# A change to a kernel

A Trainium2 kernel in raw Bass. Each change is traced through the code before it is run; then its result is given, and at the end why.

## The inputs

The reference program's inputs, by name, type and shape:

~~~text
L0_attn_x: float32 [8, 1024, 128]
L0_attn_W_in: float32 [512, 128]
L0_attn_conv_w: float32 [256, 4]
L0_attn_conv_b: float32 [256]
L0_attn_W_x: float32 [96, 256]
L0_attn_W_dt: float32 [256, 64]
L0_attn_b_dt: float32 [256]
L0_attn_A_log: float32 [256, 16]
L0_attn_Dp: float32 [256]
L0_attn_W_out: float32 [128, 256]
L0_ffn_Wqkv: float32 [384, 128]
L0_ffn_bqkv: float32 [384]
L0_ffn_Wo: float32 [128, 128]
L0_ffn_bo: float32 [128]
L0_ffn_g1: float32 [128]
L0_ffn_be1: float32 [128]
L0_ffn_g2: float32 [128]
L0_ffn_be2: float32 [128]
L0_ffn_Wg: float32 [8, 128]
L0_ffn_W1: float32 [8, 128, 512]
L0_ffn_b1: float32 [8, 512]
L0_ffn_W2: float32 [8, 512, 128]
L0_ffn_b2: float32 [8, 128]
~~~

## The kernel

This version passes the check below. Parts that the changes do not touch are left out, as marked.

~~~python
from contextlib import ExitStack
import concourse.bass as bass
from concourse import mybir
ALU = mybir.AluOpType
ACT = mybir.ActivationFunctionType
AX = mybir.AxisListType
F32 = mybir.dt.float32
BF16 = mybir.dt.bfloat16
I32 = mybir.dt.int32
P = 128
SEQS, LENGTH, D = 8, 1024, 128
DI, NST, RANK, TAPS = 256, 16, 64, 4
HEADS, HD, EXPERTS, DF = 4, 32, 8, 512
EPS = 1e-5
HALF = 512
STEPS = SEQS * LENGTH // HALF
CH = DI // P
TT = HALF // P
RING = 4
TAIL_SKIP = 3
TAIL_OUT = 12
LN_SET = "natural_log_exp_and_others"
def mamba(nc, sem, carrier, banks, sel, ident, half_neg, x, w_in_t, per_channel, w_x_t, w_dt_t, w_out_t, x1, late_loads, s_late):
    ctx = ExitStack()
    def sb(name, shape, dt=F32):
        return ctx.enter_context(nc.sbuf_tensor(name, shape, dt))
    with ctx:
        ps_y, ps_b, ps_c = banks[0:2], banks[2:4], banks[4:6]
        m0, m1 = banks[6:8]
        w_in = sb("w_in", [P, 2 * DI])
        chan = sb("chan", [P, CH * (TAPS + 3 + NST)])
        cw = chan[:, 0:CH * TAPS].rearrange("p (c k) -> p c k", c=CH)
        cb, bdt, dpw = (chan[:, CH * (TAPS + i):CH * (TAPS + i + 1)] for i in range(3))
        alog = chan[:, CH * (TAPS + 3):].rearrange("p (c n) -> p c n", c=CH)
        w_x = sb("w_x", [P, CH, P])
        w_dt = sb("w_dt", [P, DI])
        aneg = sb("aneg", [P, CH, NST])
        w_out = sb("w_out", [P, CH, D])
        xin = sb("xin", [P, TT, D])
        stat = sb("stat", [P, TT, 6])
# ... lines 41 to 46 stand in the diff
        cacc = sb("cacc", [P, CH, HALF])
        dlow = sb("dlow", [P, HALF])
        res1 = sb("res1", [32, HALF])
        mid0 = sb("mid0", [32, HALF], BF16)
        sp_abs = sb("sp_abs", [P, CH, HALF])
        sp_relu = sb("sp_relu", [P, CH, HALF])
        xc = sb("xc", [P, 2, CH, HALF])
        zs = sb("zs", [P, 2, CH, HALF])
        delta = sb("delta", [P, 2, CH, HALF])
        u = sb("u", [P, 2, CH, HALF])
        bcs = sb("bcs", [96, 2, HALF], BF16)
        hstate = sb("hstate", [P, (STEPS + SEQS) * NST * CH])
        ccarry = sb("ccarry", [P, STEPS + SEQS, CH, TAPS - 1])
        abuf = sb("abuf", [P, RING, CH, HALF])
        bx = sb("bx", [P, 2, CH, HALF])
        hbuf = sb("hbuf", [P, RING, CH, HALF])
        crep = sb("crep", [P, RING, HALF])
        cm = sb("cm", [P, RING, CH, HALF])
        xres = sb("xres", [P, TT, D])
        yd = sb("yd", [P, CH, HALF])
        yg = sb("yg", [P, CH, HALF])
        tstat = sb("tstat", [P, TT, 6])
# ... lines 69 to 74 stand in the diff
        s_ident = sem("ident_made")
        s_sel = sem("sel_made")
        s_sel0 = sem("sel_cleared")
        s_consts = sem("constants_set")
        s_aexp = sem("a_exponentiated")
        s_aneg = sem("a_negated")
        s_xin = sem("xin_loaded")
        s_fstat = sem("front_stats")
        s_fvar = sem("front_variance")
        s_frstd = sem("front_rstd")
        s_xn = sem("xn_normed")
        s_tp = sem("xn_transposed")
        s_xnT = sem("xnT_copied")
        s_xcp_mm = sem("xc_projected")
        s_z_mm = sem("z_projected")
# ... lines 90 to 98 left out
        s_mid = sem("bc_mid_split")
        s_bcs = sem("bc_split")
# ... lines 101 to 103 left out
        s_delta = sem("delta_ready")
        s_u = sem("u_ready")
# ... lines 106 to 110 left out
        s_scan = sem("scan_done")
        s_save = sem("state_saved")
        s_cm = sem("cm_ready")
        s_y = sem("y_summed")
        s_yd = sem("yd_ready")
        s_yg = sem("yg_ready")
        s_om = sem("out_projected")
        s_tstat = sem("tail_stats")
        s_tvar = sem("tail_variance")
        s_trstd = sem("tail_rstd")
        s_on = sem("out_normed")
        s_xres = sem("xres_loaded")
        s_x1 = sem("x1_ready")
# ... lines 124 to 126 left out
        x_t = x.rearrange("(g t p) d -> g p t d", t=TT, p=P)
        x1_t = x1.rearrange("(t a g l) d -> g t a l d", t=TT, a=P // 16, g=STEPS)
        def parity(g):
            return (g if isinstance(g, int) else g.guaranteed_mod_val) % 2
        def run_steps(part, engine):
            part(0, True, False)
            with engine.Fori(0, (STEPS - 2) // 2) as pair:
                part(pair * 2 + 1, False, False)
                part(pair * 2 + 2, False, False)
            part(STEPS - 1, False, True)
        @block.sync
        def _(sp):
            for dst, src in ((w_in[:, :], w_in_t),
# ... lines 140 to 144 left out
                sp.dma_start(dst, src).then_inc(s_w, 16)
            def load_x(f):
                sp.dma_start(xin[:, :, :], x_t[bass.ds(f, 1)].rearrange("o p t d -> (o p) t d")).then_inc(s_xin, 16)
            def store_x1(t):
                for j in range(TT):
                    sp.dma_start(x1_t[bass.ds(t, 1), j].rearrange("o a l d -> (o a) l d"),
                                 x1t[:, j, :]).then_inc(s_x1st, 16)
            def step(g):
                if not isinstance(g, int) or g + 2 < STEPS:
                    sp.wait_ge(s_xn, g + 2)
                    load_x(g + 2)
                if isinstance(g, int) and g == 0:
                    for dst, src in late_loads:
                        sp.dma_start(dst, src).then_inc(s_late, 16)
                else:
                    sp.wait_ge(s_x1, g)
                    store_x1(g - 1)
                sp.dma_start(xres[:, :, :], x_t[bass.ds(g, 1)].rearrange("o p t d -> (o p) t d")).then_inc(s_xres, 16)
            load_x(0)
            sp.wait_ge(s_xn, 1)
            load_x(1)
            step(0)
            with sp.Fori(1, STEPS - 2) as g:
                step(g)
            step(STEPS - 2)
            step(STEPS - 1)
            sp.wait_ge(s_x1, STEPS)
            store_x1(STEPS - 1)
            sp.wait_ge(s_x1st, 16 * TT * STEPS)
            sp.wait_ge(s_late, 16 * len(late_loads))
        @block.tensor
        def _(pe):
            def f_transpose(f):
                pe.wait_ge(s_xn, f + 1)
                if not isinstance(f, int) or f >= 1:
                    pe.wait_ge(s_sp, 2 * f)
                for t in range(TT):
                    mm = pe.transpose(m1[:, t * P:(t + 1) * P], xn[:, t, :], ident[:, :])
                mm.then_inc(s_tp, 1)
# ... lines 184 to 190 left out
            def f_z(f, c):
                if c == 0:
                    pe.wait_ge(s_xcp, 2 * f + 2)
                elif not isinstance(f, int) or f >= 1:
                    pe.wait_ge(s_sp, 2 * f)
                    if not isinstance(f, int) or f >= 3:
                        pe.wait_ge(s_on, f - 2)
                pe.matmul((m1, m0)[c][:, :], w_in[:, DI + c * P:DI + (c + 1) * P], xnT[:, :],
# ... lines 199 to 204 left out
            def f_dt(f, c):
# ... lines 206 to 208 left out
                pe.matmul((m0, m1)[c][:, :], w_dt[64:128, c * P:(c + 1) * P], dlow[64:128, :],
                          start=True, stop=True).then_inc(s_dt, 1)
            def spread(g, n):
                k = g * NST + n
                early = isinstance(g, int) and k < 2
                if n == 0:
                    pe.wait_ge(s_bcs, g + 1)
                if not early:
                    pe.wait_ge(s_bx, k - 1)
                rhs = bcs[:, parity(g), :]
# ... lines 219 to 222 left out
            def sum_state(g, n):
                pe.wait_ge(s_cm, g * NST + n + 1)
                if n == 0 and not (isinstance(g, int) and g == 0):
                    pe.wait_ge(s_yd, 2 * g)
                for c in range(CH):
                    mm = pe.matmul(ps_y[c][:, :], ident[:, :], cm[:, n % RING, c, :],
                                   start=n == 0, stop=n == NST - 1)
                mm.then_inc(s_y, 1)
            def t_project(t):
                pe.wait_ge(s_yg, t + 1)
                if isinstance(t, int) and t >= STEPS - 2:
                    pe.wait_ge(s_on, t)
                else:
                    pe.wait_ge(s_sp, 2 * t + 6)
                for j in range(TT):
                    for c in range(CH):
                        mm = pe.matmul(m0[:, j * P:(j + 1) * P], yg[:, c, j * P:(j + 1) * P], w_out[:, c, :],
                                       start=c == 0, stop=c == CH - 1)
                mm.then_inc(s_om, 1)
            def front_at(f, n):
                for at, part in ((1, lambda: f_transpose(f)), (2, lambda: f_xc(f, 0)), (3, lambda: f_xc(f, 1)),
                                 (4, lambda: f_z(f, 0)), (6, lambda: f_z(f, 1)), (8, lambda: f_dbc(f)),
                                 (10, lambda: f_dt(f, 0)), (11, lambda: f_dt(f, 1))):
                    if n == at:
                        part()
            def step(g, first, last):
                for n in range(NST):
                    if n < NST - 1:
                        spread(g, n + 1)
                    elif not last:
                        spread(g + 1, 0)
                    if not last:
                        front_at(g + 1, n)
                    if n >= 3:
                        sum_state(g, n - 3)
                    elif not first:
                        sum_state(g - 1, NST - 3 + n)
                    if n == TAIL_OUT and not first:
                        t_project(g - 1)
            pe.wait_ge(s_w, 16 * NW)
            pe.wait_ge(s_ident, 1)
            pe.wait_ge(s_sel, 1)
            for n in range(NST):
                front_at(0, n)
            spread(0, 0)
            run_steps(step, pe)
            for n in range(NST - 3, NST):
                sum_state(STEPS - 1, n)
# ... lines 271 to 276 stand in the diff
                    act.wait_ge(s_z_mm, 2 * f)
                act.activation(xnT[:, :], m1[:, :], ACT.Copy).then_inc(s_xnT, 1)
            def f_xcp(f, c):
                act.wait_ge(s_xcp_mm, 2 * f + 1 + c)
                if not isinstance(f, int) or f >= 1:
                    act.wait_ge(s_tap, 6 * f)
                    act.wait_ge(s_cc, 2 * f)
                act.activation(xcp[:, c, TAPS - 1:], m1[:, :], ACT.Copy).then_inc(s_xcp, 1)
            def f_tap0(f, c):
                act.wait_ge(s_xcp, 2 * f + 1 + c)
                act.wait_ge(s_cc, 2 * f + 1)
                if not isinstance(f, int) or f >= 1:
                    act.wait_ge(s_silu, 4 * f)
                act.activation(cacc[:, c, :], xcp[:, c, 0:HALF], ACT.Identity,
                               bias=cb[:, c:c + 1], scale=cw[:, c, 0:1]).then_inc(s_tap0, 1)
            def f_silu(f):
                act.wait_ge(s_z_mm, 2 * f + 2)
                if not isinstance(f, int) or f >= 2:
                    act.wait_ge(s_yg, f - 1)
                    act.wait_ge(s_u, f - 1)
                for c in range(CH):
                    act.activation(zs[:, parity(f), c, :], (m1, m0)[c][:, :], ACT.Silu).then_inc(s_silu, 1)
# ... lines 299 to 302 left out
            def f_split(f):
                bcf = bcs[:, parity(f), :]
# ... lines 305 to 307 left out
                act.activation(bcf[0:32, :], m1[0:32, :], ACT.Copy).then_inc(s_hi, 1)
# ... lines 309 to 311 left out
            def f_mid(f):
                bcf = bcs[:, parity(f), :]
                act.wait_ge(s_res, f + 1)
                if not isinstance(f, int) or f >= 1:
                    act.wait_ge(s_bcs, f)
                act.activation(mid0[:, :], res1[:, :], ACT.Copy).then_inc(s_mid, 1)
                act.activation(bcf[32:64, :], res1[:, :], ACT.Copy).then_inc(s_mid, 1)
            def f_softplus(f, c):
# ... lines 320 to 322 left out
                act.activation(sp_abs[:, c, :], (m0, m1)[c][:, :], ACT.Abs, bias=bdt[:, c:c + 1])
                act.activation(sp_relu[:, c, :], (m0, m1)[c][:, :], ACT.Relu, bias=bdt[:, c:c + 1]).then_inc(s_sp, 1)
            def f_softlog(f):
                act.wait_ge(s_sp, 2 * f + 2)
                act.activation(sp_abs[:, :, :], sp_abs[:, :, :], ACT.Exp, scale=-1.0).then_inc(s_spln, 1)
                act.wait_ge(s_spln, 2 * f + 1)
                act.activation(sp_abs[:, :, :], sp_abs[:, :, :], ACT.Ln, bias=1.0).then_inc(s_spln, 1)
            def decay(g, n):
                k = g * NST + n
                if n == 0:
                    act.wait_ge(s_delta, g + 1)
                if not (isinstance(g, int) and k < RING):
                    act.wait_ge(s_scan, 2 * (k - RING + 1))
                for c in range(CH):
                    e = act.activation(abuf[:, n % RING, c, :], delta[:, parity(g), c, :], ACT.Exp,
                                       scale=aneg[:, c, n:n + 1])
                e.then_inc(s_a, 1)
            def c_copy(g, n):
                k = g * NST + n
                act.wait_ge(s_crep, k + 1)
                if not (isinstance(g, int) and k < RING):
# ... lines 344 to 350 stand in the diff
                                 (12, lambda: f_softlog(f))):
                    if n == at:
                        part()
            def step(g, first, last):
                for n in range(NST):
                    if n < NST - 1:
                        decay(g, n + 1)
                        c_copy(g, n + 1)
                    elif not last:
                        decay(g + 1, 0)
# ... lines 361 to 366 stand in the diff
            act.wait_ge(s_aexp, 1)
            act.activation(aneg[:, :, :], aneg[:, :, :], ACT.Copy, scale=-1.0).then_inc(s_aneg, 1)
            for n in range(NST):
                front_at(0, n)
            act.wait_ge(s_aneg, 1)
# ... lines 372 to 380 stand in the diff
                dve.wait_ge(s_bn, 2 * count + 1)
                dve.sem_inc(carrier, 1)
                dve.wait_ge(s_consts, 1)
                for t in range(TT):
# ... lines 385 to 402 stand in the diff
                    dve.wait_ge(s_tap, 6 * f)
                dve.wait_ge(s_cc, 2 * f)
                dve.tensor_copy(xcp[:, :, 0:TAPS - 1],
                                ccarry[:, bass.ds(f, 1), :, :].rearrange("p o c k -> p (o c) k")).then_inc(s_cc, 1)
            def f_carry_out(f):
                dve.wait_ge(s_xcp, 2 * f + 2)
                dve.tensor_copy(ccarry[:, bass.ds(f + SEQS, 1), :, :].rearrange("p o c k -> p (o c) k"),
                                xcp[:, :, HALF:]).then_inc(s_cc, 1)
            def f_tap(f, k):
                for c in range(CH):
                    if k == 1:
                        dve.wait_ge(s_tap0, 2 * f + 1 + c)
                    else:
                        dve.wait_ge(s_tap, 6 * f + 2 * (k - 2) + 1 + c)
                    dve.scalar_tensor_tensor(out=cacc[:, c, :], in0=xcp[:, c, k:k + HALF], scalar=cw[:, c, k:k + 1],
                                             in1=cacc[:, c, :], op0=ALU.mult, op1=ALU.add).then_inc(s_tap, 1)
            def f_res(f):
                bcf = bcs[:, parity(f), :]
                dve.wait_ge(s_hi, f + 1)
                if not isinstance(f, int) or f >= 1:
# ... lines 423 to 432 stand in the diff
                    dve.wait_ge(s_a, (f - 1) * NST)
                    dve.wait_ge(s_u, f - 1)
                dve.tensor_tensor(delta[:, parity(f), :, :], sp_abs[:, :, :], sp_relu[:, :, :], ALU.add).then_inc(s_delta, 1)
            def make_bx(g, n):
                k = g * NST + n
                if n == 0:
                    dve.wait_ge(s_u, g + 1)
                dve.wait_ge(s_brep, k + 1)
                if not (isinstance(g, int) and k < 2):
                    dve.wait_ge(s_scan, 2 * (k - 1))
                b = ps_b[n % 2][:, :].unsqueeze(1).broadcast_to([P, CH, HALF])
                dve.tensor_tensor(bx[:, n % 2, :, :], u[:, parity(g), :, :], b, ALU.mult).then_inc(s_bx, 1)
            def scan(g, n):
                k = g * NST + n
                dve.wait_ge(s_a, k + 1)
# ... lines 448 to 463 stand in the diff
                    dve.wait_ge(s_yg, t)
# ... lines 465 to 491 stand in the diff
                for n in range(NST):
                    make_bx(g, n)
                    if n >= 1:
# ... lines 495 to 514 stand in the diff
            dve.memset(ccarry[:, 0:SEQS, :, :], 0.0).then_inc(s_consts, 1)
            dve.wait_ge(s_consts, 1)
            dve.wait_ge(s_w, 16 * NW)
            for n in range(NST):
# ... lines 519 to 530 stand in the diff
            pool.memset(ident[:, :], 0.0).then_inc(s_sel0, 1)
            pool.wait_ge(s_sel0, 2)
            pool.affine_select(out=ident[:, :], in_=ident[:, :], compare_op=ALU.not_equal, fill=1.0, base=0,
                               pattern=[[-1, P]], channel_multiplier=1).then_inc(s_ident, 1)
            for part in range(3):
                pool.affine_select(out=sel[:, :, :], in_=sel[:, :, :], compare_op=ALU.not_equal, fill=1.0,
                                   base=-32 * part, pattern=[[-1, 2 * NST], [0, P]],
                                   channel_multiplier=1).then_inc(s_sel0, 1)
                pool.wait_ge(s_sel0, 3 + part)
            pool.sem_inc(s_sel, 1)
# ... lines 541 to 546 stand in the diff
                    pool.wait_ge(s_bx, (f - 1) * NST)
                pool.tensor_tensor(u[:, parity(f), :, :], delta[:, parity(f), :, :], xc[:, parity(f), :, :], ALU.mult).then_inc(s_u, 1)
            def product(g, n):
                k = g * NST + n
                pool.wait_ge(s_scan, 2 * k + 2)
                pool.wait_ge(s_cs, k + 1)
                if not (isinstance(g, int) and k < RING):
# ... lines 554 to 562 stand in the diff
                if not isinstance(t, int) or t >= 1:
                    pool.wait_ge(s_x1st, 16 * TT * t)
                pool.tensor_tensor(x1t[:, :, :], on[:, :, :], xres[:, :, :], ALU.add).then_inc(s_x1, 1)
            def step(g, first, last):
                for n in range(NST):
                    if not last and n == 0:
                        f_rstd(g + 1)
                    if not first and n == TAIL_OUT + 1:
# ... lines 571 to 587 stand in the diff
POS = 16
CAP = SEQS * LENGTH + P
ROW = 2 * D + 1
QUADS = 18
TILES = 4 * QUADS
SCALE = HD ** -0.5
MASKED = -1e30
def attention(nc, sem, carrier, banks, ident, half_neg, w, shared, x1, routed):
    ctx = ExitStack()
    def sb(name, shape, dt=F32):
        return ctx.enter_context(nc.sbuf_tensor(name, shape, dt))
    with ctx:
        ps_s, ps_t, ps_o, ps_ot = banks[0:2], banks[2], banks[3], banks[4]
        ps_p, ps_a, ps_l = banks[5], banks[6], banks[7]
        mask_l = sb("mask_l", [POS, P], BF16)
        mask_r = sb("mask_r", [POS, HEADS, P], BF16)
        before = sb("before", [P, P], BF16)
        ones = sb("ones", [P, P], BF16)
        xg = sb("xg", [P, 2, GT, D])
        xn = sb("b_xn", [P, 2, GT, D])
        stat = sb("b_stat", [P, GT, 6])
        mv = sb("b_mv", [P, GT, 2])
        vare = sb("b_vare", [P, GT])
        rstd = sb("b_rstd", [P, GT])
# ... lines 612 to 629 left out
        yg = sb("yg1", [P, GT, D])
# ... lines 631 to 644 left out
        more = sb("more", [P, EXPERTS, SEQS * LENGTH // P])
# ... lines 646 to 649 left out
        part = sb("part", [P, TILES, EXPERTS])
# ... lines 651 to 665 left out
        S = {n: sem("B_" + n) for n in names.split()}
        x1_g = x1.rearrange("(j w p) d -> j p w d", w=GT, p=P)
        def parity(j):
            return (j if isinstance(j, int) else j.guaranteed_mod_val) % 2
# ... lines 670 to 676 left out
        def at_most(count, limit):
            return min(count, limit) if isinstance(count, int) else count
# ... lines 679 to 688 left out
        def lagged(part, j, i, lag):
            j, i = (j, i - lag) if i >= lag else (j - 1, i - lag + GT)
            if has(j):
                part(j, i)
        block = ctx.enter_context(nc.Block())
        @block.sync
        def _(sp):
            def load_x(j):
# ... lines 697 to 701 left out
                sp.dma_start(xg[:, parity(j), :, :], x1_g[bass.ds(j, 1)].rearrange("o p w d -> (o p) w d"))\
                  .then_inc(S[f"xg_loaded{parity(j)}"], 16)
            def load_pk(j):
# ... lines 705 to 707 left out
                sp.dma_start(pk[:, parity(j), :, D:2 * D], x1_g[bass.ds(j, 1)].rearrange("o p w d -> (o p) w d"))\
# ... lines 709 to 716 left out
        def _(pe):
            def b_transpose(j):
# ... lines 719 to 723 left out
                for w_ in range(GT):
                    mm = pe.transpose(ps_a[:, w_ * P:(w_ + 1) * P], xn[:, parity(j), w_, :], ident[:, :])
# ... lines 726 to 829 left out
        def _(act):
# ... lines 831 to 835 left out
            def copy_q(j):
# ... lines 837 to 839 left out
                act.activation(qT[:, parity(j), :], ps_a[:, :], ACT.Identity, bias=w["bqk"][:, 0:1])\
                   .then_inc(S["q_copied"], 1)
            def copy_k(j):
                act.wait_ge(S["k_projected"], j + 1)
                for h in range(HEADS):
                    r = slice(h * HD, (h + 1) * HD)
                    act.activation(kz[r, parity(j), :, h, :], ps_a[r, :].rearrange("p (w k) -> p w k", w=GT),
                                   ACT.Identity, bias=w["bqk"][r, 1:2]).then_inc(S["k_copied"], 1)
            def exponent(j, i):
# ... lines 849 to 852 left out
                act.activation(pr[:, i % 2, :, :], sub[:, i % 2, :, :], ACT.Exp, scale=SCALE)\
# ... lines 854 to 889 left out
        def _(dve):
            def stats(src, st, mean_var, s_bn, s_var, var_eps, j):
                for t in range(GT):
                    i = dve.bn_stats(st[:, t, :], src(t))
                i.then_inc(s_bn, 1)
                dve.wait_ge(s_bn, 2 * j + 1)
                dve.sem_inc(carrier, 1)
                for t in range(GT):
                    i = dve.bn_aggr(mean_var[:, t, :], st[:, t, :])
                i.then_inc(s_bn, 1)
                dve.wait_ge(s_bn, 2 * j + 2)
                dve.tensor_scalar(var_eps[:, :], mean_var[:, :, 1], EPS, None, ALU.add).then_inc(s_var, 1)
            def b_stats(j):
                dve.wait_ge(S[f"xg_loaded{parity(j)}"], loads(j))
                stats(lambda t: xg[:, parity(j), t, :], stat, mv, S["b_stats"], S["b_variance"], vare, j)
            def b_norm(j):
# ... lines 906 to 909 left out
                for t in range(GT):
                    i = dve.tensor_scalar(xn[:, parity(j), t, :], xg[:, parity(j), t, :], mv[:, t, 0:1],
                                          rstd[:, t:t + 1], ALU.subtract, ALU.mult)
                i.then_inc(S["b_normed"], 1)
            def copy_v(j):
# ... lines 915 to 917 left out
                bias = w["rows"][:, 0, :].rearrange("p (h e) -> p h e", h=HEADS).unsqueeze(1)
                dve.tensor_tensor(va[:, parity(j), :, :, 0:HD],
                                  ps_a[:, :].rearrange("p (w h e) -> p w h e", w=GT, h=HEADS),
                                  bias.broadcast_to([P, GT, HEADS, HD]), ALU.add).then_inc(S["v_copied"], 1)
            def less_max(j, i):
# ... lines 923 to 929 left out
                dve.tensor_tensor(sub[:, i % 2, :, :], sc, mx[:, i % 2, :].unsqueeze(2).broadcast_to([P, HEADS, P]),
                                  ALU.subtract).then_inc(S["max_subtracted"], 1)
            def norm_o(j, i):
# ... lines 933 to 939 left out
                dve.tensor_tensor(o[:, i % 2, :, :], po[:, :, 0:HD],
                                  rs[:, i % 2, :].unsqueeze(2).broadcast_to([P, HEADS, HD]), ALU.mult)\
                   .then_inc(S["o_ready"], 1)
            def residual(j):
# ... lines 944 to 947 left out
                dve.tensor_tensor(r1[:, :, :], ps_p[:, :].rearrange("p (w d) -> p w d", w=GT), xb[:, parity(j), :, :],
                                  ALU.add).then_inc(S["r1_ready"], 1)
                dve.wait_ge(S["r1_ready"], j + 1)
                stats(lambda t: r1[:, t, :], stat1, mv1, S["r1_stats"], S["r1_variance"], vare1, j)
            def norm1(j):
# ... lines 953 to 955 left out
                for t in range(GT):
                    i = dve.tensor_scalar(yn[:, t, :], r1[:, t, :], mv1[:, t, 0:1], rstd1[:, t:t + 1],
                                          ALU.subtract, ALU.mult)
                i.then_inc(S["r1_normed"], 1)
            def choose(j):
# ... lines 961 to 971 left out
                dve.tensor_tensor(eqr[:, :, :], eq[:, :, :], order, ALU.mult).then_inc(chain, 1)
# ... lines 973 to 981 left out
                for t in range(GT):
                    dve.tensor_tensor(cum[:, t + 1, :], cum[:, t, :], hot[:, t, :], ALU.add)\
# ... lines 984 to 990 left out
            def place(j):
# ... lines 992 to 994 left out
                dve.tensor_tensor(pose[:, :, :], ps_l[:, 64:64 + GT * EXPERTS].rearrange("p (w e) -> p w e", w=GT),
                                  shared["region"][:, :].unsqueeze(1).broadcast_to([P, GT, EXPERTS]), ALU.add)\
                   .then_inc(S["row_ids"], 1)
                dve.wait_ge(S["row_ids"], 5 * j + 1)
                dve.tensor_tensor(pose[:, :, :], pose[:, :, :], hot[:, :, :], ALU.mult).then_inc(S["row_ids"], 1)
                dve.wait_ge(S["row_ids"], 5 * j + 2)
                dve.tensor_reduce(dest[:, :], pose[:, :, :], AX.X, ALU.add).then_inc(S["row_ids"], 1)
# ... lines 1002 to 1005 left out
                dve.tensor_copy(pk[:, parity(j), :, 2 * D].bitcast(I32), shared["ids"][:, bass.ds(j * GT, GT)])\
# ... lines 1007 to 1048 left out
            link(dve.tensor_tensor(padf[:, 0:EXPERTS], cnt[:, :], shared["pad"][:, 0:EXPERTS], ALU.add))
            link(dve.tensor_copy(padf[:, EXPERTS:], shared["pad"][:, EXPERTS:EXPERTS + 1]))
            dve.tensor_copy(padi[:, :], padf[:, :]).then_inc(S["pad_indices"], 1)
            n128 = SEQS * LENGTH // P
            link(dve.tensor_tensor(more[:, :, :], cnt[:, :].unsqueeze(2).broadcast_to([P, EXPERTS, n128]),
                                   shared["multiples"][:, :].unsqueeze(1).broadcast_to([P, EXPERTS, n128]), ALU.is_gt))
            link(dve.tensor_reduce(tiles[:, :], more[:, :, :], AX.X, ALU.add))
            link(dve.tensor_tensor_scan(tend[:, :], onesr[:, :], tiles[:, :], 0.0, ALU.mult, ALU.add))
# ... lines 1057 to 1059 left out
            link(dve.tensor_reduce(te[:, :], full[:, :, :], AX.X, ALU.add))
            link(dve.tensor_tensor(part[:, :, :], full[:, :, :],
                                   tiles[:, :].unsqueeze(1).broadcast_to([P, TILES, EXPERTS]), ALU.mult))
            link(dve.tensor_reduce(tfirst[:, :], part[:, :, :], AX.X, ALU.add))
            link(dve.tensor_tensor(trow[:, :], shared["index"][:, :], tfirst[:, :], ALU.subtract))
            link(dve.tensor_scalar(live[:, :], te[:, :], float(EXPERTS), float(P), ALU.is_lt, ALU.mult))
            link(dve.tensor_tensor(trow[:, :], trow[:, :], live[:, :], ALU.mult))
            link(dve.scalar_tensor_tensor(out=trow[:, :], in0=te[:, :], scalar=float(CAP), in1=trow[:, :],
                                          op0=ALU.mult, op1=ALU.add))
# ... lines 1069 to 1074 left out
            dve.tensor_tensor(bres[:, :], bf[:, :], bparts[0:EXPERTS, :], ALU.subtract).then_inc(chain, 1)
# ... lines 1076 to 1079 left out
            dve.tensor_tensor(bparts[64:64 + EXPERTS, :], bres[:, :], bmid[:, :], ALU.subtract).then_inc(chain, 1)
            dve.wait_ge(chain, 6)
        @block.gpsimd
        def _(pool):
# ... lines 1084 to 1099 left out
            def root(out, var_eps, s_var, s_out, j):
                pool.wait_ge(s_var, j + 1)
                pool.tensor_tensor(out[:, :], var_eps[:, :], half_neg[:, :], ALU.pow).then_inc(s_out, 1)
            def row(i):
                return w["rows"][:, i, :].unsqueeze(1).broadcast_to([P, GT, D])
            def with_bias(j):
# ... lines 1106 to 1108 left out
                pool.tensor_tensor(xb[:, parity(j), :, :], xn[:, parity(j), :, :], row(1), ALU.add)\
                    .then_inc(S["xb_ready"], 1)
            def scale_y(j):
# ... lines 1112 to 1114 left out
                pool.tensor_tensor(yg[:, :, :], yn[:, :, :], row(2), ALU.mult).then_inc(S["y_scaled"], 1)
# ... lines 1116 to 1118 left out
                pool.tensor_tensor(pk[:, parity(j), :, 0:D], yg[:, :, :], row(3), ALU.add).then_inc(S["y_ready"], 1)
            def scatter(j):
# ... lines 1121 to 1124 left out
                for t in range(GT):
                    pool.indirect_dma_start(
                        out=routed[:, :], out_offset=bass.IndirectOffsetOnAxis(ap=desti[:, parity(j), t:t + 1], axis=0),
                        in_=pk[:, parity(j), t, :], in_offset=None).then_inc(S[f"rows_scattered{parity(j)}"], 16)
            def slot(j):
                if has(j + 1):
                    root(rstd, vare, S["b_variance"], S["b_rstd"], j + 1)
# ... lines 1132 to 1142 left out
            for e in range(EXPERTS + 1):
                pool.indirect_dma_start(
                    out=routed[:, :], out_offset=bass.IndirectOffsetOnAxis(ap=padi[:, e:e + 1], axis=0),
# ... lines 1146 to 1149 left out
def experts(nc, sem, banks, sel, ident, half_neg, w, shared, carrier, routed, out):
    ctx = ExitStack()
    SLOTS = 4
    def sb(name, shape, dt=F32):
        return ctx.enter_context(nc.sbuf_tensor(name, shape, dt))
    with ctx:
# ... lines 1156 to 1168 left out
        stat = [sb(f"d_stat{i}", [P, 4, 6]) for i in range(2)]
        mv = [sb(f"d_mv{i}", [P, 4, 2]) for i in range(2)]
        vare = [sb(f"d_vare{i}", [P, 4]) for i in range(2)]
        rstd = [sb(f"d_rstd{i}", [P, 4]) for i in range(2)]
# ... lines 1173 to 1176 left out
        S = {n: sem("D_" + n) for n in names.split()}
# ... lines 1178 to 1202 left out
        def _(sp):
            def load(q):
# ... lines 1205 to 1207 left out
                for i in range(4):
                    first = sp.value_load(shared["tile_row"][0:1, bass.ds(q * 4 + i, 1)], min_val=0,
                                          max_val=EXPERTS * CAP)
                    sp.dma_start(rows[:, fixed(q, SLOTS), i, :], routed[bass.ds(first, P), :])\
# ... lines 1212 to 1220 left out
        def _(pe):
# ... lines 1222 to 1230 left out
            def expert_of(tile):
                return pe.value_load(shared["tile_expert"][0:1, bass.ds(tile, 1)], min_val=0, max_val=EXPERTS - 1)
            def hidden(q, i):
# ... lines 1234 to 1237 left out
                pe.matmul(ps_h[i % 2][:, :], sel[:, bass.ds(e, 1), :].rearrange("p o m -> p (o m)"), bparts[:, 0:DF],
                          start=True, stop=False)
                pe.wait_ge(S["yT_copied"], tile + 1)
                pe.matmul(ps_h[i % 2][:, :], yT[:, i % 2, :], w["w1"][:, bass.ds(e, 1), :].rearrange("p o f -> p (o f)"),
# ... lines 1242 to 1250 left out
            def outward(q, i):
# ... lines 1252 to 1256 left out
                pe.matmul(dst, sel[:, bass.ds(e, 1), :].rearrange("p o m -> p (o m)"), bparts[:, DF:], start=True,
                          stop=False)
                pe.wait_ge(S["hT_copied"], tile + 1)
                for k in range(DF // P):
                    mm = pe.matmul(dst, hT[:, i % 2, k, :],
                                   w["w2"][:, bass.ds(e, 1), k, :].rearrange("p o d -> p (o d)"),
                                   start=False, stop=k == DF // P - 1)
                mm.then_inc(S["expert_summed"], 1)
            def slot(q):
                for i in range(4):
                    for lag, part in enumerate((turn_y, hidden, turn_h, outward)):
                        at = lagged(q, i, lag)
                        if at:
                            part(*at)
            run_slots(slot, pe)
        @block.scalar
        def _(act):
# ... lines 1274 to 1292 left out
            def slot(q):
                for i in range(4):
                    for lag, part in ((0, copy_yT), (1, relu), (2, copy_hT)):
                        at = lagged(q, i, lag)
                        if at:
                            part(*at)
            run_slots(slot, act)
        @block.vector
        def _(dve):
            def stats(src, n, q):
                s_bn = S[f"stats{n}"]
                for t in range(4):
                    i = dve.bn_stats(stat[n][:, t, :], src[:, t, :])
                i.then_inc(s_bn, 1)
                dve.wait_ge(s_bn, 2 * q + 1)
                dve.sem_inc(carrier, 1)
                for t in range(4):
                    i = dve.bn_aggr(mv[n][:, t, :], stat[n][:, t, :])
                i.then_inc(s_bn, 1)
                dve.wait_ge(s_bn, 2 * q + 2)
                dve.tensor_scalar(vare[n][:, :], mv[n][:, :, 1], EPS, None, ALU.add).then_inc(S[f"variance{n}"], 1)
            def norm(dst, src, n, q, done):
                dve.wait_ge(S[f"rstd{n}"], q + 1)
                for t in range(4):
                    i = dve.tensor_scalar(dst[:, t, :], src[:, t, :], mv[n][:, t, 0:1], rstd[n][:, t:t + 1],
                                          ALU.subtract, ALU.mult)
                i.then_inc(S[done], 1)
            def add_y(q):
# ... lines 1321 to 1323 left out
                dve.tensor_tensor(z0[:, :, :], ps_f[fixed(q, 2)][:, :].rearrange("p (t d) -> p t d", t=4),
                                  rows[:, fixed(q, SLOTS), :, 0:D], ALU.add).then_inc(S["z0_ready"], 1)
# ... lines 1326 to 1333 left out
            def affine(q):
# ... lines 1335 to 1337 left out
                dve.tensor_tensor(z2[:, :, :], z1[:, :, :], row(4), ALU.mult).then_inc(S["z2_ready"], 1)
# ... lines 1339 to 1341 left out
                dve.tensor_tensor(z3[:, :, :], z2[:, :, :], row(5), ALU.add).then_inc(S["z3_ready"], 1)
# ... lines 1343 to 1364 left out
        def _(pool):
            def root(n, q):
                pool.wait_ge(S[f"variance{n}"], q + 1)
                pool.tensor_tensor(rstd[n][:, :], vare[n][:, :], half_neg[:, :], ALU.pow).then_inc(S[f"rstd{n}"], 1)
            def add_x1(q):
# ... lines 1370 to 1374 left out
                pool.tensor_tensor(res[:, fixed(q, 2), :, :], z4[:, :, :], rows[:, par, :, D:2 * D], ALU.add)\
# ... lines 1376 to 1378 left out
            def scatter(q):
                pool.wait_ge(S["res_ready"], 2 * q + 2)
                pool.sem_inc(carrier, 1)
                for i in range(4):
                    pool.indirect_dma_start(
                        out=out[:, :],
                        out_offset=bass.IndirectOffsetOnAxis(ap=tokens[:, fixed(q, 2), i:i + 1], axis=0),
                        in_=res[:, fixed(q, 2), i, :], in_offset=None, bounds_check=SEQS * LENGTH - 1,
# ... lines 1387 to 1398 left out
def build(nc, x, w_in_t, per_channel, w_x_t, w_dt_t, w_out_t, wqkv_t, bqk, wo_t, wg_t, rows, biases, w1, w2,
          consts, ids, out):
    x1 = nc.dram_tensor("x1_rows", [SEQS * LENGTH, D], F32, kind="Internal").ap()
    routed = nc.dram_tensor("routed", [EXPERTS * CAP + P, ROW], F32, kind="Internal").ap()
    with ExitStack() as ctx:
        def sb(name, shape, dt=F32):
            return ctx.enter_context(nc.sbuf_tensor(name, shape, dt))
        def sem(name):
            return ctx.enter_context(nc.semaphore(name))
        banks = [ctx.enter_context(nc.psum_tensor(f"bank{i}", [P, 512], F32)) for i in range(8)]
# ... lines 1409 to 1417 left out
        at, shared = 0, {"ids": idt, "tile_row": sb("tile_row", [1, TILES], I32),
                         "tile_expert": sb("tile_expert", [1, TILES], I32)}
        for name, n in TABLE:
            shared[name] = table[:, at:at + n]
            at += n
# ... lines 1423 to 1432 left out
TABLE = (("order", EXPERTS), ("region", EXPERTS), ("pad", EXPERTS + 1), ("multiples", SEQS * LENGTH // P),
         ("index", TILES))
def kernel(**inputs):
# ... lines 1436 to 1444 left out
    cols = {"order": np.tile(EXPERTS - np.arange(EXPERTS), (P, 1)),
            "region": np.tile(CAP * np.arange(EXPERTS), (P, 1)),
            "pad": p[:, None] + CAP * np.arange(EXPERTS + 1)[None, :],
            "multiples": np.tile(P * np.arange(SEQS * LENGTH // P), (P, 1)),
# ... lines 1449 to 1451 left out
    ids = (p[:, None] // POS) * LENGTH + p[:, None] % POS + half[None, :] * HALF + tile[None, :] * POS
    ids = np.concatenate([ids, np.full((P, 1), 1 << 20)], 1).astype(np.int32)
    arrays = {
        "x": a["L0_attn_x"].reshape(SEQS, 2, HALF, D).transpose(1, 0, 2, 3).reshape(-1, D),
# ... lines 1456 to 1474 left out
    out = nc.dram_tensor("out", [SEQS * LENGTH, D], F32, kind="ExternalOutput").ap()
    build(nc, *args, out)
    r = run_bass_kernel_spmd(nc, [arrays], core_ids=[0])
    return r.results[0]["out"].reshape(SEQS, LENGTH, D)
~~~

## The check

Each version is built for the chip and then run in the instruction-level simulator with its race detector on. The run must end, and the outputs must be finite and agree with the reference within bounds. A version can fail by a data race, a semaphore race, a deadlock, NaN or inf, wrong values, a read of memory that it has not written, or a refusal by the build. The simulator fills memory that was never written with NaN and refuses most reads of bytes that still belong to an earlier tile.

## Change 1, to the kernel above

~~~diff
--- before.py
+++ after.py
@@ -41,6 +41,8 @@
         mv = sb("mv", [P, TT, 2])
         vare = sb("vare", [P, TT])
         rstd = sb("rstd", [P, TT])
+        nmean = sb("nmean", [P, TT])
+        shift = sb("shift", [P, TT])
         xn = sb("xn", [P, TT, D])
         xnT = sb("xnT", [P, HALF])
         xcp = sb("xcp", [P, CH, TAPS - 1 + HALF])
@@ -69,6 +71,8 @@
         tmv = sb("tmv", [P, TT, 2])
         tvare = sb("tvare", [P, TT])
         trstd = sb("trstd", [P, TT])
+        tnmean = sb("tnmean", [P, TT])
+        tshift = sb("tshift", [P, TT])
         on = sb("on", [P, TT, D])
         x1t = sb("x1t", [P, TT, D])
         s_w = sem("weights_loaded")
@@ -271,6 +275,22 @@
             t_project(STEPS - 1)
         @block.scalar
         def _(act):
+            def f_norm(f):
+                act.wait_ge(s_frstd, 2 * f + 2)
+                if not isinstance(f, int) or f >= 1:
+                    act.wait_ge(s_tp, f)
+                for t in range(TT):
+                    i = act.activation(xn[:, t, :], xin[:, t, :], ACT.Identity, bias=shift[:, t:t + 1],
+                                       scale=rstd[:, t:t + 1])
+                i.then_inc(s_xn, 1)
+            def t_norm(t):
+                act.wait_ge(s_trstd, 2 * t + 2)
+                if not isinstance(t, int) or t >= 1:
+                    act.wait_ge(s_x1, t)
+                for j in range(TT):
+                    i = act.activation(on[:, j, :], m0[:, j * P:(j + 1) * P], ACT.Identity, bias=tshift[:, j:j + 1],
+                                       scale=trstd[:, j:j + 1])
+                i.then_inc(s_on, 1)
             def f_xnT(f):
                 act.wait_ge(s_tp, f + 1)
                 if not isinstance(f, int) or f >= 1:
@@ -344,7 +364,7 @@
                     act.wait_ge(s_cm, k - RING + 1)
                 act.activation(crep[:, n % RING, :], ps_c[n % 2][:, :], ACT.Copy).then_inc(s_cs, 1)
             def front_at(f, n):
-                for at, part in ((1, lambda: f_xnT(f)), (2, lambda: f_xcp(f, 0)), (3, lambda: f_xcp(f, 1)),
+                for at, part in ((0, lambda: f_norm(f)), (1, lambda: f_xnT(f)), (2, lambda: f_xcp(f, 0)), (3, lambda: f_xcp(f, 1)),
                                  (4, lambda: f_tap0(f, 0)), (5, lambda: f_tap0(f, 1)), (7, lambda: f_silu(f)),
                                  (8, lambda: f_split(f)), (9, lambda: f_mid(f)),
                                  (10, lambda: f_softplus(f, 0)), (11, lambda: f_softplus(f, 1)),
@@ -361,6 +381,8 @@
                         c_copy(g + 1, 0)
                     if not last:
                         front_at(g + 1, n)
+                    if n == TAIL_OUT + 1 and not first:
+                        t_norm(g - 1)
             act.preload_act_table_set(LN_SET)
             act.wait_ge(s_w, 16 * NW)
             act.activation(aneg[:, :, :], alog, ACT.Exp).then_inc(s_aexp, 1)
@@ -372,9 +394,10 @@
             decay(0, 0)
             c_copy(0, 0)
             run_steps(step, act)
+            t_norm(STEPS - 1)
         @block.vector
         def _(dve):
-            def norm_stats(src, st, mean_var, s_bn, s_var, var_eps, count):
+            def norm_stats(src, st, mean_var, s_bn, s_var, var_eps, less_mean, count):
                 for t in range(TT):
                     i = dve.bn_stats(st[:, t, :], src(t))
                 i.then_inc(s_bn, 1)
@@ -385,18 +408,11 @@
                     i = dve.bn_aggr(mean_var[:, t, :], st[:, t, :])
                 i.then_inc(s_bn, 1)
                 dve.wait_ge(s_bn, 2 * count + 2)
-                dve.tensor_scalar(var_eps[:, :], mean_var[:, :, 1], EPS, None, ALU.add).then_inc(s_var, 1)
+                dve.tensor_scalar(var_eps[:, :], mean_var[:, :, 1], EPS, None, ALU.add)
+                dve.tensor_scalar(less_mean[:, :], mean_var[:, :, 0], -1.0, None, ALU.mult).then_inc(s_var, 1)
             def f_stats(f):
                 dve.wait_ge(s_xin, 16 * (f + 1))
-                norm_stats(lambda t: xin[:, t, :], stat, mv, s_fstat, s_fvar, vare, f)
-            def f_norm(f):
-                dve.wait_ge(s_frstd, f + 1)
-                if not isinstance(f, int) or f >= 1:
-                    dve.wait_ge(s_tp, f)
-                for t in range(TT):
-                    i = dve.tensor_scalar(xn[:, t, :], xin[:, t, :], mv[:, t, 0:1], rstd[:, t:t + 1],
-                                          ALU.subtract, ALU.mult)
-                i.then_inc(s_xn, 1)
+                norm_stats(lambda t: xin[:, t, :], stat, mv, s_fstat, s_fvar, vare, nmean, f)
             def f_carry_in(f):
                 if not isinstance(f, int) or f >= 1:
                     dve.wait_ge(s_tap0, 2 * f)
@@ -423,10 +439,6 @@
                     dve.wait_ge(s_mid, 2 * f)
                     dve.wait_ge(s_bcs, f)
                 dve.tensor_tensor(res1[:, :], m1[0:32, :], bcf[0:32, :], ALU.subtract).then_inc(s_res, 1)
-            def f_lo(f):
-                bcf = bcs[:, parity(f), :]
-                dve.wait_ge(s_mid, 2 * f + 2)
-                dve.tensor_tensor(bcf[64:96, :], res1[:, :], mid0[:, :], ALU.subtract).then_inc(s_bcs, 1)
             def f_delta(f):
                 dve.wait_ge(s_spln, 2 * f + 2)
                 if not isinstance(f, int) or f >= 2:
@@ -448,16 +460,16 @@
                 dve.wait_ge(s_bx, k + 1)
                 if not (isinstance(g, int) and k < RING):
                     dve.wait_ge(s_cm, k - RING + 1)
-                    dve.wait_ge(s_save, k - RING + 1)
+                    if n % RING == 0:
+                        dve.wait_ge(s_save, g * (NST // RING) + n // RING)
                 for c in range(CH):
                     dve.tensor_tensor_scan(hbuf[:, n % RING, c, :], abuf[:, n % RING, c, :], bx[:, n % 2, c, :],
                                            hstate[:, bass.ds(g * (NST * CH) + n * CH + c, 1)],
                                            ALU.mult, ALU.add).then_inc(s_scan, 1)
             def save(g, n):
-                k = g * NST + n
-                dve.wait_ge(s_scan, 2 * k + 2)
-                dve.tensor_copy(hstate[:, bass.ds((g + SEQS) * (NST * CH) + n * CH, CH)],
-                                hbuf[:, n % RING, :, HALF - 1]).then_inc(s_save, 1)
+                dve.wait_ge(s_scan, 2 * (g * NST + n) + 2)
+                dve.tensor_copy(hstate[:, bass.ds((g + SEQS) * (NST * CH) + (n + 1 - RING) * CH, RING * CH)],
+                                hbuf[:, :, :, HALF - 1].rearrange("p n c -> p (n c)")).then_inc(s_save, 1)
             def t_skip(t):
                 dve.wait_ge(s_y, (t + 1) * NST)
                 if not isinstance(t, int) or t >= 1:
@@ -465,27 +477,13 @@
                 for c in range(CH):
                     dve.scalar_tensor_tensor(out=yd[:, c, :], in0=xc[:, parity(t), c, :], scalar=dpw[:, c:c + 1],
                                              in1=ps_y[c][:, :], op0=ALU.mult, op1=ALU.add).then_inc(s_yd, 1)
-            def t_gate(t):
-                dve.wait_ge(s_yd, 2 * t + 2)
-                if not isinstance(t, int) or t >= 1:
-                    dve.wait_ge(s_om, t)
-                dve.tensor_tensor(yg[:, :, :], yd[:, :, :], zs[:, parity(t), :, :], ALU.mult).then_inc(s_yg, 1)
             def t_stats(t):
                 dve.wait_ge(s_om, t + 1)
-                norm_stats(lambda j: m0[:, j * P:(j + 1) * P], tstat, tmv, s_tstat, s_tvar, tvare, t)
-            def t_norm(t):
-                dve.wait_ge(s_trstd, t + 1)
-                if not isinstance(t, int) or t >= 1:
-                    dve.wait_ge(s_x1, t)
-                for j in range(TT):
-                    i = dve.tensor_scalar(on[:, j, :], m0[:, j * P:(j + 1) * P], tmv[:, j, 0:1], trstd[:, j:j + 1],
-                                          ALU.subtract, ALU.mult)
-                i.then_inc(s_on, 1)
+                norm_stats(lambda j: m0[:, j * P:(j + 1) * P], tstat, tmv, s_tstat, s_tvar, tvare, tnmean, t)
             def front_at(f, n):
-                for at, part in ((0, lambda: f_stats(f)), (1, lambda: f_norm(f)), (2, lambda: f_carry_in(f)),
+                for at, part in ((0, lambda: f_stats(f)), (2, lambda: f_carry_in(f)),
                                  (4, lambda: f_tap(f, 1)), (5, lambda: f_tap(f, 2)), (6, lambda: f_tap(f, 3)),
-                                 (7, lambda: f_carry_out(f)), (8, lambda: f_res(f)), (9, lambda: f_lo(f)),
-                                 (13, lambda: f_delta(f))):
+                                 (7, lambda: f_carry_out(f)), (8, lambda: f_res(f)), (13, lambda: f_delta(f))):
                     if n == at:
                         part()
             def step(g, first, last):
@@ -495,20 +493,17 @@
                         scan(g, n - 1)
                     elif not first:
                         scan(g - 1, NST - 1)
-                    if n >= 2:
-                        save(g, n - 2)
-                    elif not first:
-                        save(g - 1, NST - 2 + n)
+                    if n >= 1 and n % RING == 0:
+                        save(g, n - 1)
+                    elif n == 0 and not first:
+                        save(g - 1, NST - 1)
                     if not last:
                         front_at(g + 1, n)
                     if not first:
                         if n == TAIL_SKIP:
                             t_skip(g - 1)
-                            t_gate(g - 1)
                         if n == TAIL_OUT + 1:
                             t_stats(g - 1)
-                        if n == TAIL_OUT + 2:
-                            t_norm(g - 1)
             dve.memset(w_x[:, :, 32:64], 0.0)
             dve.memset(hstate[:, 0:SEQS * NST * CH], 0.0)
             dve.memset(half_neg[:, :], -0.5)
@@ -519,12 +514,9 @@
                 front_at(0, n)
             run_steps(step, dve)
             scan(STEPS - 1, NST - 1)
-            save(STEPS - 1, NST - 2)
             save(STEPS - 1, NST - 1)
             t_skip(STEPS - 1)
-            t_gate(STEPS - 1)
             t_stats(STEPS - 1)
-            t_norm(STEPS - 1)
         @block.gpsimd
         def _(pool):
             pool.memset(sel[:, :, :], 0.0).then_inc(s_sel0, 1)
@@ -541,6 +533,12 @@
             def f_rstd(f):
                 pool.wait_ge(s_fvar, f + 1)
                 pool.tensor_tensor(rstd[:, :], vare[:, :], half_neg[:, :], ALU.pow).then_inc(s_frstd, 1)
+                pool.wait_ge(s_frstd, 2 * f + 1)
+                pool.tensor_tensor(shift[:, :], nmean[:, :], rstd[:, :], ALU.mult).then_inc(s_frstd, 1)
+            def f_lo(f):
+                bcf = bcs[:, parity(f), :]
+                pool.wait_ge(s_mid, 2 * f + 2)
+                pool.tensor_tensor(bcf[64:96, :], res1[:, :], mid0[:, :], ALU.subtract).then_inc(s_bcs, 1)
             def f_u(f):
                 pool.wait_ge(s_delta, f + 1)
                 if not isinstance(f, int) or f >= 2:
@@ -554,9 +552,16 @@
                     pool.wait_ge(s_y, k - RING + 1)
                 c = crep[:, n % RING, :].unsqueeze(1).broadcast_to([P, CH, HALF])
                 pool.tensor_tensor(cm[:, n % RING, :, :], hbuf[:, n % RING, :, :], c, ALU.mult).then_inc(s_cm, 1)
+            def t_gate(t):
+                pool.wait_ge(s_yd, 2 * t + 2)
+                if not isinstance(t, int) or t >= 1:
+                    pool.wait_ge(s_om, t)
+                pool.tensor_tensor(yg[:, :, :], yd[:, :, :], zs[:, parity(t), :, :], ALU.mult).then_inc(s_yg, 1)
             def t_rstd(t):
                 pool.wait_ge(s_tvar, t + 1)
                 pool.tensor_tensor(trstd[:, :], tvare[:, :], half_neg[:, :], ALU.pow).then_inc(s_trstd, 1)
+                pool.wait_ge(s_trstd, 2 * t + 1)
+                pool.tensor_tensor(tshift[:, :], tnmean[:, :], trstd[:, :], ALU.mult).then_inc(s_trstd, 1)
             def t_add(t):
                 pool.wait_ge(s_on, t + 1)
                 pool.wait_ge(s_xres, 16 * (t + 1))
@@ -571,17 +576,23 @@
                         t_rstd(g - 1)
                     if not first and n == TAIL_OUT + 2:
                         t_add(g - 1)
+                    if not last and n == 10:
+                        f_lo(g + 1)
                     if not last and n == 13:
                         f_u(g + 1)
                     if n >= 1:
                         product(g, n - 1)
                     elif not first:
                         product(g - 1, NST - 1)
+                    if not first and n == TAIL_SKIP:
+                        t_gate(g - 1)
             pool.wait_ge(s_consts, 1)
             f_rstd(0)
+            f_lo(0)
             f_u(0)
             run_steps(step, pool)
             product(STEPS - 1, NST - 1)
+            t_gate(STEPS - 1)
             t_rstd(STEPS - 1)
             t_add(STEPS - 1)
 GROUPS, GT = 16, 4
~~~

### Trace

1. Hunks in order.
- Buffers `nmean`, `shift`, `tnmean`, `tshift`, each [P, 4] fp32.
- ScalarE gains `f_norm` (reads `xin`, `shift`, `rstd`, writes `xn`; `s_frstd`, `s_tp`, `s_xn`) and `t_norm` (reads bank `m0`, writes `on`; `s_trstd`, `s_x1`, `s_on`).
- ScalarE runs `f_norm` at n=0, `t_norm(g - 1)` at n=13, and a last `t_norm`.
- `norm_stats` adds a negated mean and moves the `s_var` increment onto it.
- VectorE loses `f_norm`, `f_lo`, `t_gate`, `t_norm`.
- `scan` waits on `s_save` only when `n % RING == 0`; `save` copies four ring slots at once.
- GpSimd: second products on `s_frstd`, `s_trstd`; `f_lo` at n=10; `t_gate` at n=3.

2. Front norm values. `shift = nmean * rstd`, and the activation gives `rstd * x + shift`, equal to (x − mean)·rstd. `s_frstd` rises by 2 per f: f=0 waits 1 then ScalarE waits 2; f=15 waits 31 and 32. `s_trstd` follows the same counts. `rstd` to `shift` is Pool after Pool, guarded by `pool.wait_ge(s_frstd, 2 * f + 1)`. `vare` is written one instruction before the one that increments `s_var`; the Trainium skill, "PSUM — Partial Sum Buffer", states that the VectorE queue is strict FIFO, so the later increment is taken to cover it.

3. Overwrites around `f_norm`. Can `rstd`/`shift` for f+1 land while ScalarE reads those of f? Chain: `s_xn` f+1, `sp.wait_ge(s_xn, g + 2)`, `load_x`, `s_xin`, `f_stats(f+1)`, `s_fvar`, `f_rstd(f+1)`. For f=0 the link is `sp.wait_ge(s_xn, 1)`. The chain orders them. `nmean` of f+1 against Pool's read for f: `s_frstd` 2f+2 precedes `s_xn` f+1, same chain. `xn` rewrite is held by `act.wait_ge(s_tp, f)`. `xin` is seen through `s_xin`, `s_fvar`, `s_frstd`.

4. Tail norm and bank `m0`. ScalarE reads `m0` after `s_trstd` 2t+2, which follows `s_tvar` t+1, which follows the `bn_stats` reads through `dve.wait_ge(s_bn, 2 * count + 2)`. The two readers do not overlap. Next TensorE write to `m0`: `t_norm(t)` runs in step t+1; `f_z(f, 1)` with f=t+3 in step t+2 waits `s_on >= f - 2 = t+1`. For t=0, f=3 meets `f >= 3`. For t=13, 14 the next writer is `t_project(14)`, `t_project(15)`, waiting `s_on >= t`. `f_dt(f, 0)` comes later in the TensorE queue than `f_z(f, 1)`. `trstd` of t+1 follows `s_om` t+2, issued after those `s_on` waits. `on` is held by `act.wait_ge(s_x1, t)`.

5. `save` indices. Step g saves at n=4, 8, 12 with argument 3, 7, 11, and argument 15 at the next n=0. Offset (n−3)·2 gives 0, 8, 16, 24, width 8; slots 0..3 hold states n−3..n in (n c) order. The last write ends at (15+8)·32+24+8 = 768 = 24·32, in bounds. Count after `save(g, 4j-1)` is 4g+j. `scan(0, 4)` waits 1, met by `save(0, 3)`; `scan(1, 0)` waits 4, met by `save(0, 15)`; `scan(15, 12)` waits 63. Slots 1..3 follow that wait in the same queue. `hstate` for g is read eight steps after it is written, behind larger `s_save` waits. The strided source has a uniform step of 512 elements across n and c, so the merge is valid.

6. `f_lo` operands on GpSimd. Inputs `res1`, `mid0` lie on partitions 0–31, output `bcf[64:96, :]` on 64–95, all in SBUF. The Trainium skill, "GPSIMD Engine Reference", says each core works on its own 16 partitions for ordinary compute, which raises doubt about a shift of 64 partitions; whether the build refuses this form the Trainium skill does not say. It stays an open possibility, not a finding. Ordering: `s_mid` 2f+2 follows `s_res`; rewrites of `res1`, `mid0` wait `s_bcs >= f`. The slot with the same parity was last read by `spread(f-2, …)`, which TensorE issues before the `f_dbc(f)` work; the waits linking `f_split` to it stand in lines left out.

7. `t_gate` on GpSimd. It waits `s_yd` 2t+2 and `s_om` t. `t_skip(t+1)` waits `s_yg`, `f_silu(f)` waits `s_yg >= f - 1` before rewriting `zs` of parity f−2. `zs` of t was written long before, with `s_yd` following the scan chain of t, which follows `f_silu(t)` in ScalarE's queue. VectorE no longer waits on `s_om` in `t_gate`, but `t_stats` has its own wait. No gap appears.

8. Cycles at n=0 of step g. ScalarE: `decay(g,1)`, `c_copy(g,1)`, then `f_norm(g+1)`. VectorE: `make_bx(g,0)`, `scan(g-1,15)`, `save`, `f_stats(g+1)`. Pool: `f_rstd(g+1)` first. `scan(g-1,15)` needs `s_cm` up to product (g−1, 11), done in the earlier step. `c_copy(g,1)` needs product (g−1, 13), also earlier. All three advance.

9. Cycles at n=3 and n=10. Pool's `t_gate(g-1)` needs `t_skip`, needing `sum_state(g-1,15)` at TensorE n=2, needing product (g−1,15) at Pool n=0. Met. `f_lo(g+1)` at Pool n=10 needs `f_mid` at ScalarE n=9, whose `c_copy(g,10)` needs product (g,6) and whose `f_res` at VectorE n=8 follows `scan(g,7)`, needing product (g,3). Pool has done through (g,8). `spread(g+1,0)` waits for it only at n=15.

10. Cycles at n=13. ScalarE: `decay(g,14)`, `c_copy(g,14)`, then `t_norm(g-1)` needing `t_rstd` first at Pool n=13, needing `t_stats` at VectorE n=13. Before it VectorE runs `make_bx(g,13)`, `scan(g,12)` (decay (g,12), product (g,8), save 4g+3) and `f_delta(g+1)` (needs `f_softlog` at ScalarE n=12). `t_project(g-1)` at TensorE n=12 follows `spread(g,13)`, `sum_state(g,9)`, needs `s_yg` g and `s_sp` 2g+4 from ScalarE n=11. `c_copy(g,14)` needs product (g,10), done at Pool n=11, and `spread(g,14)` at TensorE n=13, needing `s_bx` for (g,12). None waits on `t_norm`. Pool n=14 `t_add` then gets `s_on`. The waits in `spread` lines 219–222 are left out.

11. Prologue and epilogue. Pool: `f_rstd(0)`, `f_lo(0)`, `f_u(0)`; ScalarE's `f_norm(0)` follows `f_rstd(0)`; `sel` and `ident` are made earlier in Pool's queue. End: product (15,15), `t_gate(15)`, `t_project(15)` with `s_on >= 15` from step 15, `t_stats`, `t_rstd`, `t_norm(15)` waiting 32 and `s_x1` 15, `t_add`. The chain ends.

12. Weighing. Counts match on first, middle and last trips, no cycle forms, and values are unchanged up to rounding. The riskiest new access is ScalarE's read of `m0` in `t_norm`, closed by `act.wait_ge(s_trstd, 2 * t + 2)` and `pe.wait_ge(s_on, f - 2)`. The open doubt is the partition-shifted Pool write in `f_lo`; it is not shown to fail. The version is expected to pass.

Verdict before the run: it passes the check (chance of passing: 64 in 100).

### Result

The version failed with a data race.

~~~text
RaceCondition: Serialization hazard (Pool instruction with Q7 core 0 writing SBUF partitions 64-79 then Pool instruction with Q7 core 4 writing SBUF partitions 64-79): the earlier instruction is Pool instruction #14 and engine Pool is only synchronized with Pool instructions through #13 when the current instruction issues; two Q7 cores both reading, or both writing, the same 16 SBUF partitions at the same time can corrupt data and hang the Pool engine (seen on trn2 hardware). Make the Pool engine wait for the earlier instruction's completion before it issues the current one.
Earlier instruction:
I-3203 :  PL TensorTensor wait:S[bc_mid_split]>=2 out=[dt.bfloat16@bcs_set+65536:[[1024, 32], [1, 512]]] in=[dt.float32@res1_set:[[512, 32], [1, 512]], dt.bfloat16@mid0_set:[[512, 32], [1, 512]]] op=AluOpType.subtract  update:S[bc_split]++1
Current instruction:
I-3205 :  PL TensorTensor wait:S[delta_ready]>=1 out=[dt.float32@u_set:[[2048, 128], [1, 1024]]] in=[dt.float32@delta_set:[[2048, 128], [1, 1024]], dt.float32@xc_set:[[2048, 128], [1, 1024]]] op=AluOpType.mult  update:S[u_ready]++1
~~~

## Trying a fix

The earlier instruction is `f_lo(0)`: it waits `bc_mid_split` >= 2, reads `res1` and `mid0` from partition 0, and writes `bcf[64:96, :]`. Cores are counted from each operand's start partition, so core 0 writes 64-79. The current instruction, `f_u(0)`, writes `u` from partition 0, so core 4 writes 64-79. Its wait, `delta_ready` >= 1, does not cover #14, since nothing in that chain follows `bc_split`. Moving `f_lo` to GpSimd set this off. Step 6 doubted the shift but checked no neighbouring Pool instruction. Inside a step the same slip has two sides: `product(g, 8)` runs before `f_lo(g + 1)`, and `product(g, 9)` after it. One repair is a completion wait on both sides; placing both in `f_lo` serves every call and keeps the work on GpSimd.

~~~diff
--- before.py
+++ after.py
@@ -539,5 +539,8 @@
                 bcf = bcs[:, parity(f), :]
                 pool.wait_ge(s_mid, 2 * f + 2)
+                if not isinstance(f, int) or f >= 1:
+                    pool.wait_ge(s_cm, (f - 1) * NST + 9)
                 pool.tensor_tensor(bcf[64:96, :], res1[:, :], mid0[:, :], ALU.subtract).then_inc(s_bcs, 1)
+                pool.wait_ge(s_bcs, f + 1)
             def f_u(f):
                 pool.wait_ge(s_delta, f + 1)
~~~

At n=10 of step f-1, products 0 to 8 have been issued, so `s_cm` reaches `(f - 1) * NST + 9`; `f_lo` alone raises `s_bcs`, to f+1. Both waits count earlier Pool work, so neither adds a cycle, and later increments follow them. For f=0 the `s_mid` chain already covers the `shift` product through `s_xn`. What remains is a second fault in the moved norms, `t_gate` or the batched `save`, hidden by this early stop; their printed orders and counts hold. Chance of passing: 84 in 100.

The patched version passed the check.

The run confirms that the reported race is gone and the outputs agree; the patched version was not run on a chip. The patch cures the fault and leaves `f_lo` on GpSimd. It gives up the cores' freedom to run ahead from `product(g, 8)` into `f_lo(g + 1)`, and from there into `product(g, 9)`. The two waits were tested together, so neither is proven alone. The printed code shows no second place to mend.

## Why change 1 failed

The deciding rule comes from the message: two Q7 cores must not both read, or both write, the same 16 partitions at the same time, even in different tensors. It says that this can corrupt data and hang the Pool engine, as seen on trn2. The Trainium skill, "GPSIMD Engine Reference", adds that consecutive Pool instructions are no barrier between cores. Before the change `f_lo` ran on VectorE, outside the Q7 cores, and the printed Pool work around it kept inputs and output on the same start partition.

The trace in hindsight. Step 6 found the line but asked the wrong question, whether the build refuses "a shift of 64 partitions". It treated the shift as a matter of legality and ordered only accesses to the same buffers. Its doubt took each core to be tied to fixed partitions, which is false for the shifted operand. It passed over the cited page's warning that cores run ahead into the next Pool instruction.

Step 11 listed "`f_rstd(0)`, `f_lo(0)`, `f_u(0)`" without asking which cores write what. The printed code showed a shifted write followed by a 128-partition write, with no Pool wait on `s_bcs`. Step 9 likewise counted the products around `f_lo(g+1)` only for deadlock. Step 12 then forecast a pass with that doubt open.

The counts in steps 2, 5 and 8 to 10 recount correctly. The simulator pass settles nothing about the chip.

To carry over. When a compute instruction on GpSimd has an operand that starts on another partition than the operands of the Pool instructions around it, count the Q7 cores from each operand's start partition. Work out which core reads and which core writes each 16 partitions. Where a different core of an earlier or later Pool instruction also reads, or also writes, the same 16 partitions, in any tensor, check that waits on completion semaphores, directly or through other engines, or an explicit drain on GpSimd order the two.
